# A change to a kernel

A Trainium2 kernel in raw Bass. Each change is traced through the code before it is run; then its result is given, and at the end why.

## The inputs

From the reference program:

~~~python
kernel_name = 'mk_vit_tower_cls_d2_tok_img256_r4_6039fd'
~~~

The reference program's inputs, by name, type and shape:

~~~text
x: float32 [32, 3, 128, 128]
cls_tok: float32 [1, 1, 64]
L0_tok_Wp: float32 [768, 64]
L0_tok_bp: float32 [64]
L0_tok_W1: float32 [2, 64]
L0_tok_b1: float32 [64]
L0_tok_W2: float32 [64, 64]
L0_tok_b2: float32 [64]
L0_attn_Wq: float32 [64, 512]
L0_attn_bq: float32 [512]
L0_attn_Wk: float32 [64, 512]
L0_attn_bk: float32 [512]
L0_attn_Wv: float32 [64, 512]
L0_attn_bv: float32 [512]
L0_attn_Wu: float32 [512, 64]
L0_attn_bu: float32 [64]
L0_ffn_Wr: float32 [64, 8]
L0_ffn_br: float32 [8]
L0_ffn_W1: float32 [8, 64, 64]
L0_ffn_b1: float32 [8, 64]
L0_ffn_g1: float32 [8, 64]
L0_ffn_be1: float32 [8, 64]
L0_ffn_m1: float32 [8, 64]
L0_ffn_v1: float32 [8, 64]
L0_ffn_W2: float32 [8, 64, 64]
L0_ffn_b2: float32 [8, 64]
L0_ffn_g2: float32 [8, 64]
L0_ffn_be2: float32 [8, 64]
L0_ffn_m2: float32 [8, 64]
L0_ffn_v2: float32 [8, 64]
L0_ffn_Wo: float32 [8, 64, 64]
L0_ffn_bo: float32 [8, 64]
L1_attn_p_ri: float32 [64, 2]
L1_attn_q_ri: float32 [64, 2]
L1_attn_lambda_ri: float32 [64, 2]
L1_attn_B_ri: float32 [64, 64, 2]
L1_attn_Ct_ri: float32 [64, 64, 2]
L1_attn_D: float32 [1, 1, 64]
L1_attn_log_step: float32 [64]
L1_ffn_gate_w: float32 [64, 8]
L1_ffn_gate_b: float32 [8]
L1_ffn_w1: float32 [8, 64, 256]
L1_ffn_b1: float32 [8, 256]
L1_ffn_w2: float32 [8, 256, 64]
L1_ffn_b2: float32 [8, 64]
~~~

## The kernel

This version passes the check below. Parts that the changes do not touch are left out, as marked.

~~~python
from contextlib import ExitStack
import numpy as np
import concourse.bass as bass
from concourse import mybir
B, CH, IMG, P = 32, 3, 128, 16
D = 64
NG = IMG // P
NPOS = NG * NG
L = NPOS + 1
KT = CH * P * P // 128
NH = 8
G = 4
GB = B // G
PAIRS = B // 2
NE = 8
EP = NE // 2
F = 256
CAP = -(-5 * B * L // (4 * NE))
SC = -(-CAP // 128)
SP = -(-CAP // SC)
SL = SC * SP
DROP = 1.0e6
LN_EPS, BN_EPS = 1e-5, 1e-3
RSC = 2.0 ** -24
KW = D + L + 1
BCH = [(0, 7), (7, 7), (14, 6), (20, 6), (26, 6)]
# ... lines 27 to 29 left out
ALU = mybir.AluOpType
ACT = mybir.ActivationFunctionType
X = mybir.AxisListType.X
def shape_constants():
    l = np.arange(L)
    tau = np.tan(np.pi * l / L)
    c128 = np.zeros((128, 128 + L + 128), np.float32)
    c128[:, :128] = np.eye(128)
    c128[:, 128:128 + L] = 2.0 * RSC * tau[None]
# ... lines 39 to 46 left out
    chained = np.tile((np.arange(B // 2) > 0) * 1.0, NE)
    first = np.tile(NE - np.arange(NE), B // 2)
    cl = np.concatenate([np.cos(ang) * used, np.sin(ang) * used, tau[:, None], tri], axis=1)
    cr = np.tile(np.concatenate([chained, first]), (L, 1))
    n = np.arange(NPOS)
    xy = np.stack([n // NG / (NG - 1), n % NG / (NG - 1), np.ones(NPOS)])
    sel = np.zeros((NE, EP, 128))
    for e in range(NE):
        sel[e, e // 2, 64 * (e % 2):64 * (e % 2) + 64] = 1.0
    return {"c128": c128, "cl": cl.astype(np.float32), "cr": cr.astype(np.float32), "cxy": xy.astype(np.float32),
            "csel": sel.reshape(NE, EP * 128).astype(np.float32)}
def build(nc, t, out):
    kd = nc.dram_tensor("kernel_windows", (L, D, L), F32, kind="Internal").ap()
    slots = nc.dram_tensor("expert_slots", (NE * SL, D), F32, kind="Internal").ap()
    yslots = nc.dram_tensor("expert_out", (NE * SL, D), F32, kind="Internal").ap()
    ctx = ExitStack()
    with ctx:
        def sb(name, shape, dt=F32):
            return ctx.enter_context(nc.sbuf_tensor(name, shape, dt))
        def sem(name):
            return ctx.enter_context(nc.semaphore(name))
        ps = ctx.enter_context(nc.psum_tensor("ps", [128, 8, 512], F32))
# ... lines 69 to 105 left out
        c128 = sb("c128_sb", [128, 128 + L + 128])
        ident, ttab, cmask = c128[:, 0:128], c128[:, 128:128 + L], c128[:, 128 + L:192 + L]
        ident2 = c128[:, 192 + L:]
        cl = sb("cl_sb", [L, 2 * KW + 1 + L])
# ... lines 110 to 141 left out
        wtmp = sb("wtmp", [128, 2, 32])
        zeros = sb("zeros", [128, 256])
        va, vb = sb("va", [128, 32, 2, 8]), sb("vb", [128, 32, 2, 8])
        ks = rs[0:L, 4864:4864 + 8 * D].rearrange("p (c h) -> p c h", c=8)
# ... lines 146 to 160 left out
        wb = sb("wb", [128, EP, L])
        bow = sb("bow", [L, D])
        gwa = sb("gwa", [L, NE])
        ra = rs[0:L, 0:1536].rearrange("p (a n) -> p a n", a=6)
        ohb = sb("ohb", [L, 256], BF16)
        rb = rs[0:L, 1536:1536 + 12 * B].rearrange("p (a b) -> p a b", a=12)
        ixs, ixg = sb("ixs", [128, PAIRS], U32), sb("ixg", [128, PAIRS], U32)
        crow = sb("crow", [L, 2, B], U32)
        ics, icg, cc = sb("ics", [B, 1], U32), sb("icg", [B, 1], U32), sb("cc", [B, 1])
        cp_ = sb("cp_", [128, PAIRS])
        cl_in, ft_part = sem("cl_in"), sem("ft_part")
        cst_in, tok_in, qkv_in, s4_in, cls_in = (sem(n) for n in ("cst_in", "tok_in", "qkv_in", "s4_in", "cls_in"))
        bn_in, ffn_in, moe_in = sem("bn_in"), sem("ffn_in"), sem("moe_in")
        x_in = [sem(f"x_in{i}") for i in range(2 * CH)]
        wp_in = sem("wp_in")
        w2_zero = sem("w2_zero")
        set_v, set_p = sem("set_v"), sem("set_p")
        wt_done, wt_cp, mn_done, mn_cp = sem("wt_done"), sem("wt_cp"), sem("mn_done"), sem("mn_cp")
        r_done, r_cp, pos_done, pos_cp = sem("r_done"), sem("r_cp"), sem("pos_done"), sem("pos_cp")
        bt_done, bt_cp = sem("bt_done"), sem("bt_cp")
        bn_done, bn_cp, bn_pow, bn_ok = sem("bn_done"), sem("bn_cp"), sem("bn_pow"), sem("bn_ok")
        vstep = sem("vstep")
        g_exp, g_outer, g_shift, g_sq, g_recip, g_prod = (sem(n) for n in (
            "g_exp", "g_outer", "g_shift", "g_sq", "g_recip", "g_prod"))
        g_den, vab_ok, kk_done, kk_cp, at_ok, kx_done, kx_ok = (sem(n) for n in (
            "g_den", "vab_ok", "kk_done", "kk_cp", "at_ok", "kx_done", "kx_ok"))
        kd_out, t_in, t_zero = sem("kd_out"), sem("t_in"), sem("t_zero")
        xr_ok, xt_done, xt_cv, xt_ca = sem("xr_ok"), sem("xt_done"), sem("xt_cv"), sem("xt_ca")
        emb_done, et_cp, lt_done, h0_ok = sem("emb_done"), sem("et_cp"), sem("lt_done"), sem("h0_ok")
        ln_mean, ln_vs, ln_cen, ln_pow, ln_u = (sem(n) for n in ("ln_mean", "ln_vs", "ln_cen", "ln_pow", "ln_u"))
        ut_done, ut_cp = sem("ut_done"), sem("ut_cp")
        z_done, z_cp, v_done, v_cp = sem("z_done"), sem("z_cp"), sem("v_done"), sem("v_cp")
        s_done, msk_ok, mx_ok, sub_ok, exp_ok, sum_ok, rc_ok, p_ok = (sem(n) for n in (
            "s_done", "msk_ok", "mx_ok", "sub_ok", "exp_ok", "sum_ok", "rc_ok", "p_ok"))
        pt_done, pt_cp, pv_done, bu_add, o_add = (sem(n) for n in ("pt_done", "pt_cp", "pv_done", "bu_add", "o_add"))
        ft_ok, lg_done, rt_exp, w_ok, wtt_done, wtt_cp, wb_done, wb_cp, bow_add = (sem(n) for n in (
            "ft_ok", "lg_done", "rt_exp", "w_ok", "wtt_done", "wtt_cp", "wb_done", "wb_cp", "bow_add"))
        l1_done, r1_ok, l2_done, r2_ok, wm_ok, l3_step, y3_cp, yt_done, y_add = (sem(n) for n in (
            "l1_done", "r1_ok", "l2_done", "r2_ok", "wm_ok", "l3_step", "y3_cp", "yt_done", "y_add"))
        cv_done, cv_add, cls_add = sem("cv_done"), sem("cv_add"), sem("cls_add")
        gt_done, gt_sub, gt_exp, oh_ok, pre_done, idx_ok, co_ok = (sem(n) for n in (
            "gt_done", "gt_sub", "gt_exp", "oh_ok", "pre_done", "idx_ok", "co_ok"))
        ixg_ok = sem("ixg_ok")
        z_out, sc_out, xe_one, w1_zero = sem("z_out"), sem("sc_out"), sem("xe_one"), sem("w1_zero")
        xb_in = [sem(f"xb_in{i}") for i in range(4)]
        xe_done, xe_cp, f1_done, f1_ca, f1_cv, f2_done, yb_ok, y_out = (sem(n) for n in (
            "xe_done", "xe_cp", "f1_done", "f1_ca", "f1_cv", "f2_done", "yb_ok", "y_out"))
        yg_in = [sem(f"yg_in{g}") for g in range(G)]
        yc_in, uc_in, hc_in, ic_in, icc_in = sem("yc_in"), sem("uc_in"), sem("hc_in"), sem("ic_in"), sem("icc_in")
        up_ok, hp_ok, fin_ok, o_out = sem("up_ok"), sem("hp_ok"), sem("fin_ok"), sem("o_out")
        def bank(i, n=512, rows=128, at=0):
            return ps[0:rows, i, at:at + n]
        def grp(x, g):
            return x[:, GB * g:GB * g + GB]
        def pairs_of(x, a, g=0, n=B):
            return x[:, GB * g + a:GB * g + n:2]
        def variances(i):
            return i + 1 if i <= 2 * G else i
        def turn_bank(i, q):
            return {2 * G - 2: 4 + q, 2 * G - 1: 5 + 2 * q}.get(i, q)
        def by_scalar(r):
            return r % 2 == 1 or (r >= 4 * CH and r % 4 == 2)
        def patches_moved(r, scalar):
            return sum(by_scalar(i) == scalar for i in range(r + 1))
        def move_patches(eng, r):
            c, k, g = r // 4, (r % 4) // 2, r % 2
            out_ = xt[:, 2 * (c % CH) + k, :, :, 4 * g:4 * g + 4].rearrange("p b y x -> p x (b y)")
            in_ = bank(r % 4).rearrange("p (x n) -> p x n", x=4)
            return eng.copy(out_, in_) if by_scalar(r) else eng.tensor_copy(out_, in_)
        block = ctx.enter_context(nc.Block())
        @block.sync
        def _(sp):
            for c in range(2 * CH):
                src = t["x"][16 * (c // CH):16 * (c // CH) + 16, c % CH].rearrange("b (g y) x -> b g (y x)", g=NG)
                if c >= NX:
                    sp.wait_ge(xr_ok, 2 * (c - NX + 1))
                q = 2048 * (c % NX)
                sp.dma_start(rx[:, q:q + 2048], src).then_inc(x_in[c], 16)
            sp.dma_start(cl[:, :], t["cl"]).then_inc(cl_in, 16)
            for j, name in enumerate(("v1", "g1", "b1", "m1", "be1", "v2", "g2", "b2", "m2", "be2")):
                sp.dma_start(bnr[EP * j:EP * j + EP, :],
                             t["L0_ffn_" + name].rearrange("(p e) h -> p (e h)", e=2)).then_inc(bn_in, 16)
            sp.wait_ge(set_p, N_SET_P)
            for q in range(NE * SC // 4):
                sp.dma_start(slots.rearrange("(p q c) d -> q p (c d)", p=SP, c=4)[q], zeros[0:SP, :]).then_inc(z_out, 16)
            sp.dma_start(wra[0:D, :], t["L0_ffn_Wr"]).then_inc(ffn_in, 16)
            sp.dma_start(wra[D:L, :], t["L0_ffn_br"].unsqueeze(0)).then_inc(ffn_in, 16)
            sp.dma_start(bof[:, :], t["L0_ffn_bo"]).then_inc(ffn_in, 16)
            sp.wait_ge(kk_done, 1)
            sp.dma_start(w1r[0:D, :, :], t["L0_ffn_W1"].rearrange("e d h -> d e h")).then_inc(ffn_in, 16)
            sp.dma_start(wof[:, :, :], t["L0_ffn_Wo"].rearrange("(p e) h d -> (e h) p d", e=2)).then_inc(ffn_in, 16)
            sp.dma_start(csel[:, :], t["csel"]).then_inc(ffn_in, 16)
            sp.wait_ge(w2_zero, 1)
            for q in range(2):
                sp.dma_start(w2f[D * q:D * q + D, :, D * q:D * q + D],
                             t["L0_ffn_W2"].rearrange("(p e) h k -> e h p k", e=2)[q]).then_inc(ffn_in, 16)
            sp.wait_ge(kx_ok, 1)
            windows = bass.AP(kx[:, :].tensor, kx[:, D:D + 1].offset, [kx[:, :].ap[0], [-1, D], [1, D]])
            sp.dma_start(kd[0:D, :, 0:D].rearrange("m h l -> h m l"), windows).then_inc(kd_out, 16)
            sp.dma_start(kd[D:L].rearrange("a h l -> h (a l)"), kx[:, D + 1:KW]).then_inc(kd_out, 16)
            sp.wait_ge(kd_out, 32)
            sp.dma_start(toep[0:D, :, 0:D], kd[0:D, :, 0:D]).then_inc(t_in, 16)
            sp.dma_start(toep[D:L, :, :], kd[D:L]).then_inc(t_in, 16)
            sp.wait_ge(pv_done, PAIRS)
            sp.dma_start(cr, t["cr"]).then_inc(moe_in, 16)
            sp.dma_start(gwa[0:D, :], t["L1_ffn_gate_w"]).then_inc(moe_in, 16)
            sp.dma_start(gwa[D:L, :], t["L1_ffn_gate_b"].unsqueeze(0)).then_inc(moe_in, 16)
            sp.wait_ge(w1_zero, 1)
            sp.dma_start(w1e[0:D, :, :], t["L1_ffn_w1"].rearrange("e d f -> d e f")).then_inc(moe_in, 16)
            sp.dma_start(w1e[D:L, :, :], t["L1_ffn_b1"].unsqueeze(0)).then_inc(moe_in, 16)
            sp.dma_start(w2e[:, :, :, :], t["L1_ffn_w2"].rearrange("e (f p) d -> p e f d", p=128)).then_inc(moe_in, 16)
            sp.dma_start(b2e[:, :, :], t["L1_ffn_b2"].partition_broadcast(128)).then_inc(moe_in, 16)
            sp.wait_ge(ln_u, 4 * G)
            sp.dma_start(uc, uu[D:L, :, :]).then_inc(uc_in, 16)
            sp.dma_start(hc, hh[D:L, :, :]).then_inc(hc_in, 16)
            sp.wait_ge(idx_ok, 5)
            sp.dma_start(ics[:, :], crow[D:L, 0, :]).then_inc(ic_in, 16)
            sp.wait_ge(ixg_ok, 3)
            sp.dma_start(icg[:, :], crow[D:L, 1, :]).then_inc(ic_in, 16)
            sp.wait_ge(co_ok, 1)
            sp.dma_start(cc[:, :], rb[D:L, 10, :]).then_inc(icc_in, 16)
            sp.wait_ge(sc_out, 16 * (PAIRS + 1))
            for q in range(4):
                n = NE // 4
                sp.dma_start(xb[0:SP, SC * n * q:SC * n * (q + 1), :].rearrange("p (e c) d -> p e (c d)", e=n),
                             slots[SL * n * q:SL * n * (q + 1), :].rearrange("(e p c) d -> p e (c d)", e=n, c=SC)[0:SP]
                             ).then_inc(xb_in[q], 16)
            for e in range(NE):
                sp.wait_ge(yb_ok, e + 1)
                sp.dma_start(yslots[SL * e:SL * e + SL, :].rearrange("(p c) d -> p (c d)", c=SC)[0:SP],
                             yb[0:SP, SC * e:SC * e + SC, :].rearrange("p c d -> p (c d)")).then_inc(y_out, 16)
            sp.wait_ge(fin_ok, 1)
            sp.dma_start(out[:, 0, :], hc).then_inc(o_out, 16)
            for c, (p0, n) in enumerate(OCH):
                sp.wait_ge(fin_ok, c + 2)
                for a in range(2):
                    sp.dma_start(out[2 * p0 + a:2 * (p0 + n):2, 1:L, :].rearrange("b l d -> l b d"),
                                 hp[D * a:D * a + D, p0:p0 + n, :]).then_inc(o_out, 16)
            sp.wait_ge(o_out, 16 * 9)
        @block.gpsimd
        def _(po):
            po.dma_start(cxy[:, :], t["cxy"]).then_inc(tok_in, 16)
            po.dma_start(w1t[0:2, :], t["L0_tok_W1"]).then_inc(tok_in, 16)
            po.dma_start(w1t[2:3, :], t["L0_tok_b1"].unsqueeze(0)).then_inc(tok_in, 16)
            po.dma_start(w2t[0:D, :], t["L0_tok_W2"]).then_inc(tok_in, 16)
            po.dma_start(w2t[D:L, :], t["L0_tok_b2"].unsqueeze(0)).then_inc(tok_in, 16)
            po.dma_start(bpt[:, :], t["L0_tok_bp"].unsqueeze(0)).then_inc(tok_in, 16)
            for n, (tile, value) in enumerate(((ones[:, :], 1.0), (rr[D:L, :], 1.0), (expo[:, :], -0.5),
                                (mm_[:, :, :], 0.0), (nn_[:, :, :, :], 0.0), (ut[D:128, :, :], 0.0),
                                (ut[D:L, :, :], 1.0), (zeros[:, :], 0.0),
                                (va[:, :, :, :], 0.0), (vb[:, :, :, :], 0.0))):
                po.memset(tile, value).then_inc(set_p, 1)
                po.wait_ge(set_p, n + 1)
            po.dma_start(hh[D:L, :, :], t["cls_tok"].rearrange("a b d -> (a b) d").broadcast_to([B, D]).unsqueeze(0)
                         ).then_inc(cls_in, 16)
            po.dma_start(bub[:, :], t["L0_attn_bu"].partition_broadcast(L)).then_inc(cls_in, 16)
            for r, name in ((lam, "lambda"), (pri, "p"), (qri, "q")):
                for q in range(2):
                    po.dma_start(r[D * q:D * q + D, :], t[f"L1_attn_{name}_ri"]).then_inc(s4_in, 16)
            for q in range(2):
                po.dma_start(lsb[D * q:D * q + D, :],
                             t["L1_attn_log_step"][32 * q:32 * q + 32].partition_broadcast(D)).then_inc(s4_in, 16)
            for q, name in enumerate(("B", "Ct")):
                po.dma_start(bct[:, q], t[f"L1_attn_{name}_ri"].rearrange("(a h) n r -> h a n r", a=2)).then_inc(s4_in, 16)
            po.dma_start(dcol[:, :], t["L1_attn_D"].rearrange("a b h -> (a b h)").unsqueeze(1)).then_inc(s4_in, 16)
            def centre(i):
                po.wait_ge(ln_mean, i + 1)
                g = i % G
                if i >= 3 * G:
                    po.wait_ge(cv_done, 4)
                elif i >= G:
                    po.wait_ge(ut_done, 2 * (i - G) + 2)
                po.tensor_tensor(grp(uu, g), grp(hh, g), lmean[:, GB * i:GB * i + GB, :].broadcast_to([L, GB, D]),
                                 ALU.subtract).then_inc(ln_cen, 1)
            def root(i, n):
                po.wait_ge(ln_vs, variances(i))
                v = slice(GB * i, GB * (i + n))
                po.tensor_tensor(lrs[:, v, 0], lvs[:, v, 0], expo[0:L, 0:GB * n], ALU.pow).then_inc(ln_pow, 1)
            def norm(p):
                po.wait_ge(rc_ok, p + 1)
                if p >= 2:
                    po.wait_ge(pt_done, p - 1)
                po.tensor_tensor(pp[p % 2].rearrange("p (h j) -> p h j", h=NH),
                                 sx[p % 3].rearrange("p (h j) -> p h j", h=NH),
                                 rc[:, p % 3].unsqueeze(2).broadcast_to([128, NH, 64]), ALU.mult).then_inc(p_ok, 1)
            def bias_u(g):
                po.wait_ge(ln_cen, g + 1)
                po.wait_ge(cls_in, 32)
                po.tensor_tensor(grp(hh, g), grp(hh, g), bub[:, :].unsqueeze(1).broadcast_to([L, GB, D]),
                                 ALU.add).then_inc(bu_add, 1)
# ... lines 351 to 362 left out
                    po.wait_ge(kk_done, 1)
                    po.memset(w2f[:, :, :], 0.0).then_inc(w2_zero, 1)
                    po.wait_ge(w2_zero, 1)
                    po.memset(w1r[D:128, :, :], 0.0).then_inc(w2_zero, 1)
                    po.wait_ge(w2_zero, 2)
                if p < PAIRS:
                    norm(p)
                if 1 <= p <= 8:
                    po.wait_ge(g_recip, p)
                    v = slice(4 * (p - 1), 4 * p)
                    po.tensor_tensor(g_winv[:, v], g_w[:, v], g_inv[:, v], ALU.mult).then_inc(g_prod, 1)
                if p == 8:
                    po.wait_ge(bn_cp, 3)
                    for i in range(2):
                        po.tensor_tensor(bna[:, 2 * i, :], bn[:, 5 * i, :], expo[:, 0:EP], ALU.pow).then_inc(bn_pow, 1)
                if p in CENTRE2:
                    centre(G + CENTRE2.index(p))
                    root(G + CENTRE2.index(p), 1)
            po.wait_ge(wb_cp, 2)
            for g in range(G):
                po.wait_ge(ln_cen, G + g + 1)
                po.tensor_tensor(grp(hh, g), grp(hh, g), bow[:, :].unsqueeze(1).broadcast_to([L, GB, D]),
                                 ALU.add).then_inc(bow_add, 1)
            po.wait_ge(bow_add, G)
            po.memset(xe[D:128, :, :], 0.0).then_inc(xe_one, 1)
            po.wait_ge(xe_one, 1)
            po.memset(xe[D:L, :, :], 1.0).then_inc(xe_one, 1)
            po.wait_ge(xe_one, 2)
            po.memset(w1e[D:128, :, :], 0.0).then_inc(w1_zero, 1)
            po.wait_ge(w1_zero, 1)
            for i, n in ((2 * G, 2), *((j, 1) for j in range(2 * G + 2, 4 * G))):
                if i not in (3 * G - 1, 3 * G + 1):
                    centre(i)
                if n == 2:
                    centre(i + 1)
                root(i, n)
            po.wait_ge(z_out, 16 * NE * SC // 4)
            for c in range(PAIRS):
                if c % (PAIRS // 2) == 0:
                    po.wait_ge(up_ok, G * (2 * c // PAIRS + 1))
                    po.wait_ge(idx_ok, 4 * c // PAIRS + 2)
                po.indirect_dma_start(out=slots, out_offset=bass.IndirectOffsetOnAxis(ap=ixs[:, c:c + 1], axis=0),
                                      in_=up[:, c, :], in_offset=None, bounds_check=NE * SL - 1,
                                      oob_is_err=False).then_inc(sc_out, 16)
            po.wait_ge(uc_in, 16)
            po.wait_ge(ic_in, 32)
            po.indirect_dma_start(out=slots, out_offset=bass.IndirectOffsetOnAxis(ap=ics[:, :], axis=0),
                                  in_=uc, in_offset=None, bounds_check=NE * SL - 1,
                                  oob_is_err=False).then_inc(sc_out, 16)
            po.wait_ge(y_out, 16 * NE)
            po.indirect_dma_start(out=yc, out_offset=None, in_=yslots,
                                  in_offset=bass.IndirectOffsetOnAxis(ap=icg[:, :], axis=0),
                                  bounds_check=NE * SL - 1, oob_is_err=False).then_inc(yc_in, 16)
            for c in range(PAIRS):
                po.indirect_dma_start(out=yg[:, c, :], out_offset=None, in_=yslots,
                                      in_offset=bass.IndirectOffsetOnAxis(ap=ixg[:, c:c + 1], axis=0),
                                      bounds_check=NE * SL - 1, oob_is_err=False).then_inc(yg_in[max(i for i in range(4) if OCH[i][0] <= c)], 16)
        @block.scalar
        def _(sc):
            sc.dma_start(c128[:, :], t["c128"]).then_inc(cst_in, 16)
            sc.dma_start(wp[:, :, :], t["L0_tok_Wp"].rearrange("(k p) d -> p k d", p=128)).then_inc(wp_in, 16)
            for w, n in zip(wqkv, "qkv"):
                sc.dma_start(w[0:D, :], t[f"L0_attn_W{n}"]).then_inc(qkv_in, 16)
                sc.dma_start(w[D:L, :], t[f"L0_attn_b{n}"].unsqueeze(0)).then_inc(qkv_in, 16)
            sc.dma_start(wu[:, :, :], t["L0_attn_Wu"].rearrange("(h e) d -> e h d", h=NH)).then_inc(qkv_in, 16)
            def patches(c):
                for r in range(4 * c, 4 * c + 4):
                    if by_scalar(r):
                        sc.wait_ge(xt_done, r + 1)
                        move_patches(sc, r).then_inc(xt_ca, 1)
            def embedded(a):
                sc.wait_ge(emb_done, a + 1)
                sc.copy(et[:, a, :], bank(4)).then_inc(et_cp, 1)
            def turned(i, attention):
                for q in range(2):
                    sc.wait_ge(ut_done, 2 * i + q + 1)
                    if i == 0 and q == 0:
                        sc.wait_ge(set_p, N_SET_P)
                    b0 = GB * (i % G) + 4 * q
                    src = bank(turn_bank(i, q), 4 * L, D).rearrange("p (b l) -> p b l", b=4)
                    if attention:
                        sc.copy(ut[0:D, b0:b0 + 4, 1:L], src[:, :, 0:D])
                        sc.copy(ut[0:D, b0:b0 + 4, 0:1], src[:, :, D:L]).then_inc(ut_cp, 1)
                    else:
                        sc.copy(ut[0:D, b0:b0 + 4, :], src).then_inc(ut_cp, 1)
            def keys(g, h):
                sc.wait_ge(z_done, NH * g + h + 1)
                sc.copy(zz[g][:, :, h, :], bank(h % 2).rearrange("p (b j) -> p b j", b=GB)).then_inc(z_cp, 1)
            def values(g, q):
                sc.wait_ge(v_done, 4 * g + q + 1)
                b0 = GB * g + 2 * q
                sc.copy(vv[:, b0:b0 + 2].rearrange("p b h d -> p (b h d)"), bank(2)).then_inc(v_cp, 1)
            def expo_(p):
                sc.wait_ge(sub_ok, p + 1)
                sc.activation(sx[p % 3], sx[p % 3], ACT.Exp, scale=float(D) ** -0.5).then_inc(exp_ok, 1)
            def ptcopy(p):
                sc.wait_ge(pt_done, p + 1)
                if p >= 2:
                    sc.wait_ge(pv_done, p - 1)
                sc.copy(pt[p % 2], bank(5)).then_inc(pt_cp, 1)
            def relu1(k):
                sc.wait_ge(l1_done, k + 1)
                if k >= 2:
                    sc.wait_ge(l2_done, k - 1)
                if k == 0:
                    sc.wait_ge(bn_ok, 2)
                    sc.wait_ge(pv_done, 12)
                n = BCH[k // EP][1] * L
                sc.activation(h1[k % 2][:, 0:n], bank(k % 2, n), ACT.Relu, bias=bna[:, 1, k % EP:k % EP + 1],
                              scale=bna[:, 0, k % EP:k % EP + 1]).then_inc(r1_ok, 1)
            def relu2(k):
                sc.wait_ge(l2_done, k + 1)
                if k == 4:
                    sc.wait_ge(pv_done, PAIRS)
                if k >= 8:
                    sc.wait_ge(wm_ok, k - 7)
                n = BCH[k // EP][1] * L
                sc.activation(h2[k % 8][:, 0:n], bank(2 + k % 2, n), ACT.Relu, bias=bna[:, 3, k % EP:k % EP + 1],
                              scale=bna[:, 2, k % EP:k % EP + 1]).then_inc(r2_ok, 1)
            def mixed(c):
                sc.wait_ge(l3_step, 2 * (c + 1))
                if c >= 2:
                    sc.wait_ge(yt_done, c - 1)
                n = BCH[c][1] * L
                sc.copy(y3[c % 2][:, 0:n], bank(4 + c % 2, n)).then_inc(y3_cp, 1)
            steps = EP * len(BCH)
            def experts(k):
                if k < steps:
                    relu1(k)
                if 1 <= k <= steps:
                    relu2(k - 1)
                if k in (2, 5):
                    turned(2 * G - (2 if k == 2 else 1), False)
                if k == 7:
                    sc.wait_ge(rt_exp, 1)
                    sc.activation(rt[:, 8:16], bank(6, NE, L), ACT.Exp, bias=rt[:, 0:1],
                                  accum_out=rt[:, 1:2]).then_inc(rt_exp, 1)
                if k in STEP3[1::2]:
                    mixed(STEP3[1::2].index(k))
# ... lines 502 to 513 left out
            sc.activation(g_inv, g_w, ACT.Square).then_inc(g_sq, 1)
            turned(0, True)
            for q in range(4):
                keys(0, 2 * q)
                keys(0, 2 * q + 1)
                values(0, q)
            for p in range(PAIRS + 2):
                g, r = p // 4 + 1, p % 4
                prep = g < G
                if prep and r == 0:
                    turned(g, True)
                if prep:
                    keys(g, 2 * r)
# ... lines 527 to 535 left out
                if p in TURN2:
                    turned(G + TURN2.index(p), False)
            for k in range(2, STEP3[-1] + 1):
                experts(k)
# ... lines 540 to 545 left out
            def gate_exp(s):
                sc.wait_ge(gt_sub, s + 1)
                e_ = ra[:, 0, 128 * s:128 * s + 128]
                sc.activation(e_, e_, ACT.Exp).then_inc(gt_exp, 1)
            def rows(g):
                for a in range(2):
                    sc.copy(up[D * a:D * a + D, 4 * g:4 * g + 4, :],
                            pairs_of(uu[0:D], a, g, GB)).then_inc(up_ok, 1)
            turned(2 * G, False)
            rows(0)
            turned(2 * G + 1, False)
            rows(1)
            gate_exp(0)
            for g in (2, 3):
                turned(2 * G + g, False)
            for g in (2, 3):
                rows(g)
            gate_exp(1)
            for a in range(2):
                sc.copy(hp[D * a:D * a + D, :, :], pairs_of(hh[0:D], a)).then_inc(hp_ok, 1)
            sc.wait_ge(xe_one, 2)
            for e in range(NE + 1):
                if e < NE:
# ... lines 569 to 576 left out
        def _(ve):
            steps = [0]
            def chain(ins):
                ins.then_inc(vstep, 1)
                steps[0] += 1
                ve.wait_ge(vstep, steps[0])
            def mean(i):
                g = i % G
                v = slice(GB * i, GB * i + GB)
                for b in range(GB):
                    m = ve.bn_stats(bst[:, i, b, :], hh[:, GB * g + b, :])
                chain(m)
                chain(ve.tensor_tensor(lsum[:, v, :], bst[:, i, :, 1:3], bst[:, i, :, 4:6], ALU.add))
                ve.tensor_scalar(lmean[:, v, 0], lsum[:, v, 0], 0.5, None, ALU.mult).then_inc(ln_mean, 1)
            def var(i, n=1):
                v = slice(GB * i, GB * (i + n))
                half_mean = bst[:, i:i + n, :, :].rearrange("p i b s -> p (i b) s")
                chain(ve.tensor_tensor(ldif[:, v, 0], half_mean[:, :, 1], half_mean[:, :, 4], ALU.subtract))
                chain(ve.scalar_tensor_tensor(lsqd[:, v, 0], ldif[:, v, 0], D / 4.0, ldif[:, v, 0], ALU.mult, ALU.mult))
                chain(ve.tensor_tensor(lsqd[:, v, 0], lsqd[:, v, 0], lsum[:, v, 1], ALU.add))
                ve.tensor_scalar(lvs[:, v, 0], lsqd[:, v, 0], 1.0 / D, LN_EPS, ALU.mult, ALU.add).then_inc(ln_vs, 1)
            def own_centre(i):
                ve.tensor_tensor(grp(uu, i % G), grp(hh, i % G),
                                 lmean[:, GB * i:GB * i + GB, :].broadcast_to([L, GB, D]),
                                 ALU.subtract).then_inc(ln_cen, 1)
            def scale(i):
                ve.wait_ge(ln_pow, variances(i))
                ve.wait_ge(ln_cen, i + 1)
                ve.tensor_tensor(grp(uu, i % G), grp(uu, i % G),
                                 lrs[:, GB * i:GB * i + GB, :].broadcast_to([L, GB, D]), ALU.mult).then_inc(ln_u, 1)
            def rearranged(c):
                ve.wait_ge(x_in[c], 16)
                if c >= 2:
                    ve.wait_ge(xt_done, 4 * (c - 1))
                for k in range(2):
                    ve.tensor_copy(xr[c % 2][:, k].rearrange("p g (y x) -> p g y x", y=8),
                                   ximg[:, c % NX, 8 * k:8 * k + 8, :].rearrange("p y (g x) -> p g y x", g=NG)
                                   ).then_inc(xr_ok, 1)
            def patches(c):
                for r in range(4 * c, 4 * c + 4):
                    if not by_scalar(r):
                        ve.wait_ge(xt_done, r + 1)
                        move_patches(ve, r).then_inc(xt_cv, 1)
            def tokens(g):
                ve.wait_ge(lt_done, g + 1)
                if g == 0:
                    ve.wait_ge(pos_cp, 1)
                    ve.wait_ge(cls_in, 32)
                ve.tensor_tensor(grp(hh[0:NPOS], g), bank(5 - g % 2, 512, NPOS).rearrange("p (b d) -> p b d", b=GB),
                                 posb[:, :].unsqueeze(1).broadcast_to([NPOS, GB, D]), ALU.add).then_inc(h0_ok, 1)
                ve.wait_ge(h0_ok, g + 1)
# ... lines 628 to 713 left out
            def by_head(x):
                return x.rearrange("p (h j) -> p h j", h=NH)
            def rowmax(p):
                ve.wait_ge(s_done, p + 1)
                if p >= 3:
                    ve.wait_ge(p_ok, p - 2)
                ve.tensor_tensor(by_head(sx[p % 3]), by_head(bank(3 + p % 2)),
                                 cmask.unsqueeze(1).broadcast_to([128, NH, 64]), ALU.add).then_inc(msk_ok, 1)
                ve.wait_ge(msk_ok, p + 1)
                ve.tensor_reduce(mx[:, p % 3], by_head(sx[p % 3]), X, ALU.max).then_inc(mx_ok, 1)
                ve.wait_ge(mx_ok, p + 1)
                ve.tensor_tensor(by_head(sx[p % 3]), by_head(sx[p % 3]),
                                 mx[:, p % 3].unsqueeze(2).broadcast_to([128, NH, 64]), ALU.subtract).then_inc(sub_ok, 1)
            def rowsum(p):
                ve.wait_ge(exp_ok, p + 1)
                ve.tensor_reduce(mx[:, p % 3], by_head(sx[p % 3]), X, ALU.add).then_inc(sum_ok, 1)
                ve.wait_ge(sum_ok, p + 1)
                ve.reciprocal(rc[:, p % 3], mx[:, p % 3]).then_inc(rc_ok, 1)
            def attended(g):
                ve.wait_ge(pv_done, 4 * (g + 1))
                ve.wait_ge(bu_add, g + 1)
                for a in range(2):
                    h = pairs_of(hh[0:NPOS], a, g, GB)
                    ve.tensor_tensor(h, h, ps[D * a:D * a + D, 7, 0:256].rearrange("p (b d) -> p b d", d=D),
                                     ALU.add).then_inc(o_add, 1)
                ve.wait_ge(o_add, 2 * g + 2)
            def feature(g):
                ve.wait_ge(ut_cp, 2 * (G + g) + 2)
                ve.tensor_reduce(fpart[:, :, g], grp(ut[0:L], g).rearrange("p b l -> p l b"), X, ALU.add).then_inc(ft_part, 1)
            def batch_norm(part):
                if part == 0:
# ... lines 745 to 747 left out
                    for i in range(2):
                        ve.tensor_scalar(bn[:, 5 * i], bn[:, 5 * i], BN_EPS, None, ALU.add).then_inc(bn_cp, 1)
                else:
                    ve.wait_ge(bn_pow, 2)
                    for i in range(2):
# ... lines 753 to 758 left out
            def tt(dst, x, y, op):
                chain(ve.tensor_tensor(dst, x, y, op))
            def at_roots(part):
# ... lines 762 to 777 left out
                elif part == 1:
# ... lines 779 to 785 left out
                    tt(a_[6], a_[6], a_[4], ALU.mult)
                else:
                    tt(a_[5], k_[0], a_[5], ALU.subtract)
                    tt(a_[6], k_[1], a_[6], ALU.subtract)
# ... lines 790 to 823 left out
            ve.wait_ge(lg_done, 1)
            ve.tensor_reduce(rt[:, 0:1], bank(6, NE, L), X, ALU.max, negate=True).then_inc(rt_exp, 1)
            ve.wait_ge(rt_exp, 2)
            chain(ve.reciprocal(rt[:, 2:3], rt[:, 1:2]))
# ... lines 828 to 833 left out
            def weigh(k):
                ve.wait_ge(r2_ok, k + 1)
                if k >= 4:
                    ve.wait_ge(l3_step, (k - 4) // 2 + 1)
                if k == 0:
                    ve.wait_ge(wb_cp, 2)
                nb = BCH[k // EP][1]
                ve.tensor_tensor(h2w[k % 4][:, 0:nb * L].rearrange("p (b l) -> p b l", b=nb),
                                 h2[k % 8][:, 0:nb * L].rearrange("p (b l) -> p b l", b=nb),
                                 wb[:, k % EP].unsqueeze(1).broadcast_to([128, nb, L]), ALU.mult).then_inc(wm_ok, 1)
            def fed(c):
                b0, nb = BCH[c]
                ve.wait_ge(yt_done, c + 1)
                if c == 0:
                    ve.wait_ge(bow_add, G)
                ve.tensor_tensor(hh[:, b0:b0 + nb], hh[:, b0:b0 + nb],
                                 bank(6 + c % 2, nb * D, L).rearrange("p (b d) -> p b d", b=nb),
                                 ALU.add).then_inc(y_add, 1)
                ve.wait_ge(y_add, c + 1)
            for k in range(EP * len(BCH) + 4):
                if k < EP * len(BCH):
                    weigh(k)
                if k == 2:
# ... lines 857 to 898 left out
            HB = B // 2
            def be(x):
                return x.rearrange("p (b e) -> p b e", e=NE)
            def eb(x):
                return x.rearrange("p (e b) -> p b e", b=HB)
            def over(x):
                return x.unsqueeze(2).broadcast_to([L, HB, NE])
# ... lines 906 to 971 left out
            def guarded(h, y, probability, ok, r1, r2):
                chain(ve.tensor_tensor(y, y, probability, ALU.mult))
                chain(ve.tensor_scalar(ok, y, 0.0, 0.0, ALU.mult, ALU.is_equal))
                chain(ve.tensor_scalar(r1, y, 0.0, 1.0e4, ALU.is_gt, ALU.mult))
                chain(ve.tensor_scalar(r2, y, 0.0, -1.0e4, ALU.is_lt, ALU.mult))
                chain(ve.tensor_tensor(r1, r1, r2, ALU.add))
                chain(ve.copy_predicated(r1, ok, y))
                ve.tensor_tensor(h, h, r1, ALU.add).then_inc(fin_ok, 1)
# ... lines 980 to 991 left out
        def _(pe):
            def turn_patches(c):
                for k in range(2):
                    pe.wait_ge(xr_ok, 2 * c + k + 1)
                    for g in range(2):
                        r = 4 * c + 2 * k + g
                        if r >= 4:
                            pe.wait_ge(xt_ca if by_scalar(r - 4) else xt_cv, patches_moved(r - 4, by_scalar(r - 4)))
                        for x in range(4):
                            m = pe.transpose(bank(r % 4, 128, 128, 128 * x), xr[c % 2][:, k, 4 * g + x, :], ident)
                        m.then_inc(xt_done, 1)
            def embed(a):
                pe.wait_ge(xt_cv, patches_moved(12 * a + 11, False))
                pe.wait_ge(xt_ca, patches_moved(12 * a + 11, True))
                if a:
                    pe.wait_ge(h0_ok, 2)
                for k in range(KT):
                    for q in range(2):
                        m = pe.matmul(ps[D * q:D * q + D, 4, :], wp[:, k, :],
                                      xt[:, k, GB * q:GB * q + GB].rearrange("p b y x -> p (b y x)"),
                                      start=(k == 0), stop=(k == KT - 1))
                m.then_inc(emb_done, 1)
            def turn_tokens(g):
                pe.wait_ge(et_cp, g // 2 + 1)
                if g >= 2:
                    pe.wait_ge(h0_ok, g - 1)
                q = D * (g % 2)
                for b in range(GB):
                    m = pe.transpose(bank(5 - g % 2, D, NPOS, D * b), et[q:q + D, g // 2, NPOS * b:NPOS * b + NPOS],
                                     ident[q:q + D, q:q + D])
                m.then_inc(lt_done, 1)
            def turn_norm(i):
                pe.wait_ge(ln_u, i + 1)
                for q in range(2):
                    for j in range(4):
                        m = pe.transpose(bank(turn_bank(i, q), L, D, L * j), uu[:, GB * (i % G) + 4 * q + j, :],
                                         ident[0:L, 0:L])
                    m.then_inc(ut_done, 1)
            def keys(g, h):
                if h >= 2:
                    pe.wait_ge(z_cp, NH * g + h - 1)
                else:
                    pe.wait_ge(ut_cp, 2 * g + 2)
                pe.matmul(bank(h % 2), mm_[:, h, :], grp(ut, g)[:, :, 0:D],
                          start=True, stop=True).then_inc(z_done, 1)
            def values(g, q):
                if 4 * g + q >= 1:
                    pe.wait_ge(v_cp, 4 * g + q)
                for b in range(2):
                    for a in range(2):
                        m = pe.matmul(ps[D * a:D * a + D, 2, 256 * b:256 * b + 256],
                                      ut[:, GB * g + 2 * q + b, 0:D],
                                      nn_[:, a].rearrange("p h d -> p (h d)"), start=True, stop=True)
                m.then_inc(v_done, 1)
            pe.wait_ge(cst_in, 16)
# ... lines 1047 to 1052 left out
            pe.wait_ge(set_p, 2)
            pe.matmul(bank(6, NPOS, D), w1t[:, :], cxy[:, :], start=True, stop=True).then_inc(r_done, 1)
            pe.wait_ge(r_cp, 1)
            pe.matmul(bank(7, D, NPOS), rr[:, :], w2t[:, :], start=True, stop=False)
            pe.matmul(bank(7, D, NPOS), ones[:, :], bpt[:, :], start=False, stop=True).then_inc(pos_done, 1)
            for g in range(2):
                turn_tokens(g)
# ... lines 1060 to 1062 left out
            pe.wait_ge(pos_cp, 1)
            pe.wait_ge(xt_cv, patches_moved(23, False))
            pe.wait_ge(xt_ca, patches_moved(23, True))
            for i in range(6):
                for j in range(4):
                    h = 4 * (i % 2) + j
                    m = pe.transpose(bank(WTB[i], L, D, L * j), wqkv[i // 2][:, D * h:D * h + D], ident[0:L, 0:L])
                m.then_inc(wt_done, 1)
            pe.wait_ge(s4_in, 16 * N_S4)
            pe.wait_ge(h0_ok, 1)
            for i in range(4):
                m = pe.transpose(bank(5, 32, 128, 32 * i),
                                 bct[:, i // 2, :, :, i % 2].rearrange("p a n -> p (a n)"), ident[0:32, 0:32])
            m.then_inc(bt_done, 1)
            embed(1)
            pe.wait_ge(wt_cp, 6)
            for h in range(NH):
                m = pe.matmul(bank(6 + h // 4, L, L, L * (h % 4)), wt[1][:, h, :], wt[0][:, h, :], start=True, stop=True)
                if h % 4 == 3:
                    m.then_inc(mn_done, 1)
            for h in range(NH):
                m = pe.matmul(bank(2, D, L, D * h), wt[2][:, h, :], wu[:, h, :], start=True, stop=True)
            m.then_inc(mn_done, 1)
            turn_norm(0)
# ... lines 1087 to 1094 left out
            def scores(p):
                if p == 0:
                    pe.wait_ge(h0_ok, G)
                if p >= 2:
                    pe.wait_ge(msk_ok, p - 1)
                pe.wait_ge(z_cp, NH * (p // 4) + NH)
                for a in range(2):
                    b = 2 * p + a
                    m = pe.matmul(ps[D * a:D * a + D, 3 + p % 2, :], ut[:, b, 1:L],
                                  zz[b // GB][:, b % GB].rearrange("p h j -> p (h j)"), start=True, stop=True)
                m.then_inc(s_done, 1)
            def turn_probs(p):
                pe.wait_ge(p_ok, p + 1)
                if p >= 1:
                    pe.wait_ge(pt_cp, p)
                for j in range(4):
                    m = pe.transpose(bank(5, 128, 128, 128 * j), pp[p % 2][:, 128 * j:128 * j + 128], ident)
                m.then_inc(pt_done, 1)
            def attend(p):
                pe.wait_ge(pt_cp, p + 1)
                pe.wait_ge(v_cp, p + 1)
                if p % 4 == 0 and p:
                    pe.wait_ge(o_add, p // 2)
                for j in range(4):
                    for a in range(2):
                        m = pe.matmul(ps[D * a:D * a + D, 7, D * (p % 4):D * (p % 4) + D],
                                      pt[p % 2][:, 128 * j + D * a:128 * j + D * a + D],
                                      vv[:, 2 * p + a, j, :], start=(j == 0), stop=(j == 3))
                m.then_inc(pv_done, 1)
            def layer1(k):
                if k >= 2:
                    pe.wait_ge(r1_ok, k - 1)
                b0, nb = BCH[k // EP]
                a = k % EP
                pe.wait_ge(ut_cp, 2 * G + (b0 + nb - 1) // 4 + 1)
                pe.matmul(bank(k % 2, nb * L), w1r[:, 2 * a:2 * a + 2, :].rearrange("p e h -> p (e h)"),
                          ut[:, b0:b0 + nb].rearrange("p b l -> p (b l)"), start=True, stop=True).then_inc(l1_done, 1)
            def layer2(k):
                pe.wait_ge(r1_ok, k + 1)
                if k == 0:
                    pe.wait_ge(v_cp, 4 * G)
                    pe.wait_ge(msk_ok, PAIRS - 1)
                if k >= 2:
                    pe.wait_ge(r2_ok, k - 1)
                n = BCH[k // EP][1] * L
                pe.matmul(bank(2 + k % 2, n), w2f[:, k % EP, :], h1[k % 2][:, 0:n],
                          start=True, stop=True).then_inc(l2_done, 1)
            def layer3(k):
                pe.wait_ge(wm_ok, k + 1)
                c, a = k // EP, k % EP
                if a == 1 and c >= 2:
                    pe.wait_ge(y3_cp, c - 1)
                n = BCH[c][1] * L
                for q in range(2):
                    m = pe.matmul(ps[D * q:D * q + D, 4 + c % 2, 0:n], wof[:, a - 1 + q, :],
                                  h2w[(k - 1 + q) % 4][:, 0:n], start=(a == 1), stop=(a == EP - 1))
                m.then_inc(l3_step, 1)
            def turn_mixed(c):
                pe.wait_ge(y3_cp, c + 1)
                if c >= 2:
                    pe.wait_ge(y_add, c - 1)
                if c < 2:
                    pe.wait_ge((kx_ok, wb_cp)[c], c + 1)
                for b in range(BCH[c][1]):
                    m = pe.matmul(bank(6 + c % 2, D, L, D * b), y3[c % 2][:, L * b:L * b + L], ident2,
                                  start=True, stop=True)
                m.then_inc(yt_done, 1)
            def experts(k):
                if k < EP * len(BCH):
                    layer1(k)
                if 1 <= k <= EP * len(BCH):
                    layer2(k - 1)
                if k == 2:
                    turn_norm(2 * G - 2)
                if k == 5:
                    pe.wait_ge(o_add, 2 * G)
                    pe.wait_ge(ut_cp, 4 * G - 2)
                    turn_norm(2 * G - 1)
                if k == 7:
                    pe.wait_ge(ft_ok, 1)
                    pe.wait_ge(kk_cp, 1)
                    pe.matmul(bank(6, NE, L), feat[:, :], wra[:, :], start=True, stop=True).then_inc(lg_done, 1)
                if k == 8:
                    pe.wait_ge(w_ok, 1)
                    pe.transpose(bank(6, L, NE), rt[:, 16:24], ident[0:L, 0:L]).then_inc(wtt_done, 1)
                    pe.wait_ge(wtt_cp, 1)
                    for a in range(EP):
                        pe.matmul(bank(7, L, 128, L * a), csel[:, 128 * a:128 * a + 128], wtt[:, :], start=True, stop=True)
                    pe.matmul(bank(7, D, L, EP * L), wtt[:, :], bof[:, :], start=True, stop=True).then_inc(wb_done, 1)
                if k == 9:
                    pe.wait_ge(at_ok, 1)
                    pe.wait_ge(wtt_cp, 1)
                    pe.matmul(bank(6, KW, D), kt_[:, 8, :], cosx, start=True, stop=False)
                    pe.matmul(bank(6, KW, D), kt_[:, 9, :], sinx, start=False, stop=True).then_inc(kx_done, 1)
                if k in STEP3:
                    layer3(2 * STEP3.index(k) + 1)
                if k - 1 in STEP3[1::2]:
                    turn_mixed(STEP3[1::2].index(k - 1))
            for p in range(PAIRS + 2):
# ... lines 1194 to 1199 left out
                    scores(p)
                if prep:
                    keys(g, 2 * r)
                if p == PAIRS:
                    pe.wait_ge(bn_ok, 2)
                    pe.wait_ge(ffn_in, 16 * N_FFN)
                    pe.wait_ge(w2_zero, 2)
                    pe.wait_ge(ut_cp, 2 * (G + 2))
                if p >= PAIRS:
                    experts(p - PAIRS)
                if p >= 2:
                    turn_probs(p - 2)
                if prep:
                    keys(g, 2 * r + 1)
                    values(g, r)
                if p == 1:
                    pe.wait_ge(bn_in, 160)
                    pe.transpose(bank(6, 40), bnr[:, :], ident[0:40, 0:40]).then_inc(bn_done, 1)
                if 11 <= p < 14:
                    if p == 11:
                        pe.wait_ge(vab_ok, 6)
                        pe.wait_ge(g_prod, 8)
                        pe.wait_ge(bn_cp, 1)
                    for h in range(11 * (p - 11), min(32, 11 * (p - 10))):
                        pe.matmul(bank(6, 16, L, 16 * h), g_inv[:, h, :], va[:, h].rearrange("p a c -> p (a c)"),
                                  start=True, stop=False)
                        m = pe.matmul(bank(6, 16, L, 16 * h), g_winv[:, h, :], vb[:, h].rearrange("p a c -> p (a c)"),
                                      start=False, stop=True)
                    if p == 13:
                        m.then_inc(kk_done, 1)
                if p >= 2:
                    attend(p - 2)
                if p in TURN2:
                    i = TURN2.index(p)
                    if i == 0:
                        pe.wait_ge(z_cp, NH * G)
                    else:
                        pe.wait_ge(ut_cp, 2 * (G + i))
                    turn_norm(G + i)
            pe.wait_ge(msk_ok, PAIRS)
            pe.wait_ge(pt_cp, PAIRS)
            for k in range(2, STEP3[-1] + 2):
                experts(k)
            pe.wait_ge(ln_u, 3 * G)
            pe.wait_ge(t_in, 32)
            pe.wait_ge(t_zero, 1)
            pe.wait_ge(r2_ok, EP * len(BCH))
            for q in range(4):
                for j in range(8):
                    for a in range(2):
                        h = 16 * q + 8 * a + j
                        m = pe.matmul(ps[D * a:D * a + D, q, B * j:B * j + B], toep[:, h, 0:NPOS], uu[:, :, h],
                                      start=True, stop=True)
                m.then_inc(cv_done, 1)
            pe.wait_ge(cv_add, 8)
            pe.wait_ge(y_add, len(BCH))
            pe.wait_ge(moe_in, 16 * 7)
            def turn_last(g):
                if g:
                    pe.wait_ge(ut_cp, 2 * (2 * G + g))
                pe.wait_ge(ln_u, 3 * G + g + 1)
                for q in range(2):
                    for j in range(4):
                        m = pe.transpose(bank(q, L, D, L * j), uu[:, GB * g + 4 * q + j, :], ident[0:L, 0:L])
                    m.then_inc(ut_done, 1)
            def gate(g):
                pe.wait_ge(ut_cp, 2 * (2 * G + g) + 2)
                for b in range(GB):
                    m = pe.matmul(bank(6 + g // 2, NE, L, NE * (GB * (g % 2) + b)), ut[0:L, GB * g + b, :], gwa[:, :],
                                  start=True, stop=True)
                if g % 2:
                    m.then_inc(gt_done, 1)
            def queue(s):
                pe.wait_ge(oh_ok, s + 1)
                hot = ohb[:, 128 * s:128 * s + 128]
                pe.matmul(bank(2 + 2 * s, 128, L), tribf[:, :], hot, start=True, stop=True).then_inc(pre_done, 1)
                pe.matmul(bank(3 + 2 * s, 128, L), onebf[:, :], hot, start=True, stop=True).then_inc(pre_done, 1)
            pe.wait_ge(set_v, 2)
            for g in range(G):
                turn_last(g)
                if g == G - 1:
                    queue(0)
                gate(g)
            queue(1)
            pe.wait_ge(idx_ok, 5)
            pe.wait_ge(co_ok, 1)
            def turn_slots(e):
                pe.wait_ge(xb_in[e // (NE // 4)], 16)
                if e >= 2:
                    pe.wait_ge(xe_cp, e - 1)
                for c in range(SC):
                    m = pe.transpose(bank(e % 2, SP, D, SP * c), xb[0:SP, SC * e + c, :], ident[0:SP, 0:SP])
                m.then_inc(xe_done, 1)
            def up_(e):
                pe.wait_ge(xe_cp, e + 1)
                for f in range(2):
                    if e:
                        pe.wait_ge(f1_cv if f else f1_ca, e)
                    pe.matmul(bank(2 + f, SL), w1e[:, e, 128 * f:128 * f + 128], xe[:, e, :],
                              start=True, stop=True).then_inc(f1_done, 1)
            def down(e):
                pe.wait_ge(f1_ca, e + 1)
                pe.wait_ge(f1_cv, e + 1)
                if e >= 2:
                    pe.wait_ge(yb_ok, e - 1)
                for c in range(SC):
                    for f in range(2):
                        m = pe.matmul(bank(4 + e % 2, D, SP, D * c), hm[e % 2][:, f, SP * c:SP * c + SP],
                                      w2e[:, e, f, :], start=(f == 0), stop=(f == 1))
                m.then_inc(f2_done, 1)
            for e in range(NE + 2):
                if e < NE:
                    turn_slots(e)
                if 1 <= e <= NE:
                    up_(e - 1)
                if e >= 2:
                    down(e - 2)
WTB = (0, 1, 2, 3, 6, 7)
STEP3 = (10, 11, 13, 14, 15, 17, 18, 20, 21, 22)
OCH = ((0, 5), (5, 5), (10, 4), (14, 2))
CENTRE2 = (5, 9, 15, 17)
TURN2 = (13, 14)
NX = 5
N_S4, N_FFN, N_SET_P = 11, 8, 10
_INS = ["x", "cls_tok", "L0_tok_Wp", "L0_tok_bp", "L0_tok_W1", "L0_tok_b1", "L0_tok_W2", "L0_tok_b2",
        "L0_attn_Wq", "L0_attn_bq", "L0_attn_Wk", "L0_attn_bk", "L0_attn_Wv", "L0_attn_bv", "L0_attn_Wu",
        "L0_attn_bu", "L0_ffn_Wr", "L0_ffn_br", "L0_ffn_W1", "L0_ffn_b1", "L0_ffn_g1", "L0_ffn_be1",
        "L0_ffn_m1", "L0_ffn_v1", "L0_ffn_W2", "L0_ffn_b2", "L0_ffn_g2", "L0_ffn_be2", "L0_ffn_m2",
        "L0_ffn_v2", "L0_ffn_Wo", "L0_ffn_bo", "L1_attn_p_ri", "L1_attn_q_ri", "L1_attn_lambda_ri",
        "L1_attn_B_ri", "L1_attn_Ct_ri", "L1_attn_D", "L1_attn_log_step", "L1_ffn_gate_w",
        "L1_ffn_gate_b", "L1_ffn_w1", "L1_ffn_b1", "L1_ffn_w2", "L1_ffn_b2"]
def kernel(**inputs):
    import concourse.bacc as bacc
    from concourse.bass_utils import run_bass_kernel_spmd
    nc = bacc.Bacc("TRN2", target_bir_lowering=False, num_devices=1)
    arrays, tensors = {}, {}
    for name in _INS:
# ... lines 1337 to 1339 left out
    for key, a in arrays.items():
        tensors[key[3:]] = nc.dram_tensor(key, a.shape, mybir.dt.from_np(a.dtype), kind="ExternalInput").ap()
    out = nc.dram_tensor("out", (B, L, D), F32, kind="ExternalOutput").ap()
# ... lines 1343 to 1346 left out
~~~

## The check

Each version is built for the chip and then run in the instruction-level simulator with its race detector on. The run must end, and the outputs must be finite and agree with the reference within bounds. A version can fail by a data race, a semaphore race, a deadlock, NaN or inf, wrong values, a read of memory that it has not written, or a refusal by the build. The simulator fills memory that was never written with NaN and refuses most reads of bytes that still belong to an earlier tile.

## Change 1, to the kernel above

~~~diff
--- before.py
+++ after.py
@@ -201,7 +201,7 @@
         gt_done, gt_sub, gt_exp, oh_ok, pre_done, idx_ok, co_ok = (sem(n) for n in (
             "gt_done", "gt_sub", "gt_exp", "oh_ok", "pre_done", "idx_ok", "co_ok"))
         ixg_ok = sem("ixg_ok")
-        z_out, sc_out, xe_one, w1_zero = sem("z_out"), sem("sc_out"), sem("xe_one"), sem("w1_zero")
+        z_out, sc_near, sc_out, xe_one, w1_zero = sem("z_out"), sem("sc_near"), sem("sc_out"), sem("xe_one"), sem("w1_zero")
         xb_in = [sem(f"xb_in{i}") for i in range(4)]
         xe_done, xe_cp, f1_done, f1_ca, f1_cv, f2_done, yb_ok, y_out = (sem(n) for n in (
             "xe_done", "xe_cp", "f1_done", "f1_ca", "f1_cv", "f2_done", "yb_ok", "y_out"))
@@ -279,7 +279,8 @@
             sp.dma_start(icg[:, :], crow[D:L, 1, :]).then_inc(ic_in, 16)
             sp.wait_ge(co_ok, 1)
             sp.dma_start(cc[:, :], rb[D:L, 10, :]).then_inc(icc_in, 16)
-            sp.wait_ge(sc_out, 16 * (PAIRS + 1))
+            sp.wait_ge(sc_near, 16)
+            sp.wait_ge(sc_out, 16 * PAIRS)
             for q in range(4):
                 n = NE // 4
                 sp.dma_start(xb[0:SP, SC * n * q:SC * n * (q + 1), :].rearrange("p (e c) d -> p e (c d)", e=n),
@@ -403,7 +404,7 @@
                     po.wait_ge(idx_ok, 4 * c // PAIRS + 2)
                 po.indirect_dma_start(out=slots, out_offset=bass.IndirectOffsetOnAxis(ap=ixs[:, c:c + 1], axis=0),
                                       in_=up[:, c, :], in_offset=None, bounds_check=NE * SL - 1,
-                                      oob_is_err=False).then_inc(sc_out, 16)
+                                      oob_is_err=False).then_inc(sc_near if c == PAIRS - 3 else sc_out, 16)
             po.wait_ge(uc_in, 16)
             po.wait_ge(ic_in, 32)
             po.indirect_dma_start(out=slots, out_offset=bass.IndirectOffsetOnAxis(ap=ics[:, :], axis=0),
@@ -1240,10 +1241,14 @@
             pe.wait_ge(pt_cp, PAIRS)
             for k in range(2, STEP3[-1] + 2):
                 experts(k)
+            def keep_warm(b, n):
+                for _ in range(n):
+                    pe.matmul(bank(b, 256), ident, zeros[:, :], start=True, stop=True)
+            pe.wait_ge(r2_ok, EP * len(BCH))
+            keep_warm(2, 7)
             pe.wait_ge(ln_u, 3 * G)
             pe.wait_ge(t_in, 32)
             pe.wait_ge(t_zero, 1)
-            pe.wait_ge(r2_ok, EP * len(BCH))
             for q in range(4):
                 for j in range(8):
                     for a in range(2):
@@ -1283,6 +1288,8 @@
             queue(1)
             pe.wait_ge(idx_ok, 5)
             pe.wait_ge(co_ok, 1)
+            pe.wait_ge(sc_near, 16)
+            keep_warm(0, 6)
             def turn_slots(e):
                 pe.wait_ge(xb_in[e // (NE // 4)], 16)
                 if e >= 2:
~~~

### Trace

1. The diff, hunk by hunk.
- Hunk 1 adds the semaphore `sc_near`.
- Hunk 2 replaces sync's wait `sc_out >= 16 * (PAIRS + 1)` with `sc_near >= 16` and `sc_out >= 16 * PAIRS`.
- Hunk 3 routes the increment of scatter c == PAIRS - 3 = 13 to `sc_near`.
- Hunk 4 adds `keep_warm`. It moves the `r2_ok` wait ahead of the `ln_u`, `t_in` and `t_zero` waits. It then issues 7 matmuls into bank 2, columns 0:256.
- Hunk 5 adds PE's wait `sc_near >= 16` and 6 matmuls into bank 0, columns 0:256.

2. Scatter counts. B = 32, so PAIRS = 16. The loop runs c = 0..15. Trips 0, 1, ..., 12, 14 and 15 increment `sc_out`, which is 15 DMAs. Trip 13 increments `sc_near`. The class-row scatter still ends `.then_inc(sc_out, 16)`. The total on `sc_out` is 15 * 16 + 16 = 256, and the new wait asks for 16 * 16 = 256. `sc_near` totals 16 and the wait asks for 16. Sync therefore still waits for all 17 scatters before it reads `slots`.

3. Can another increment meet either wait early? The Trainium skill's DMA page says that only the full count proves landing, and that DMAs sharing a semaphore may fill each other's counts. `sc_out` is waited on only at its grand total, so no partial mixture meets it. `sc_near` has a single incrementing DMA, so 16 means that DMA is complete. The count is sound on both. Whether a left-out line also waits on `sc_out` cannot be seen. Every printed use is accounted for.

4. Does PE's wait on `sc_near` close a cycle? Scatter 13 is issued after `z_out`, `up_ok >= G * 2 = 8` and `idx_ok >= 4 * 8 // 16 + 2 = 4`. The eight `up_ok` come from scalar's `rows(0..3)`, two each. Those follow `turned(2*G + g)`, which needs `ut_done` from PE's `turn_last(0..3)`. These precede the new wait. `idx_ok` is already required at 5 by PE just before. Gpsimd's centring and roots depend on `cv_done` and on vector steps that PE has fed earlier. No scatter needs `xe_done` or anything PE does after the new wait, so there is no cycle.

5. Does the earlier `r2_ok` wait close a cycle? It asks for EP * len(BCH) = 4 * 5 = 20. `relu2(19)` runs in scalar's `experts(20)`. It needs `l2_done` 20 from PE's `experts(20)`, and `wm_ok >= 12`. `weigh(11)` needs `l3_step >= (11 - 4) // 2 + 1 = 4`. PE's loop runs k = 2..22, so `layer2(19)` and all ten `layer3` calls are issued before this point. Nothing in `relu2` needs a convolution, so exchanging the waits is harmless for progress.

6. Is bank 2 free at `keep_warm(2, 7)`? The last tenants of banks 2 and 3 are `layer2(k)` outputs `bank(2 + k % 2, n)`, read by `relu2(k)`. The last on bank 2 is k = 18, and `r2_ok >= 20` covers its read. Earlier tenants include `values` (read by scalar with `v_cp`, waited on at `4 * G` in `layer2(0)`) and the weight and image transposes of the start. Layer 3 uses banks 4 and 5, and `turn_mixed` uses 6 and 7. With `r2_ok` placed ahead of the warm matmuls, no reader is on bank 2. Had the wait stayed in its old place, `relu2(18)` would be exposed; the hunk moves it first.

7. The convolution then writes bank 2 at q = 2 with `start=True`, on the same engine. The TensorE page says matmuls start and complete in program order. The zeros stored first are overwritten over all 8 * 32 = 256 columns and both partition halves (a = 0, 1). `has_written` bits set by the warm matmuls do not matter, because each convolution matmul starts its own group and none accumulates later. Both streams have operands starting at partition 0, so row-tile starts do not differ. Vector reads bank 2 only behind `cv_done`.

8. Is bank 0 free at `keep_warm(0, 6)`? Convolution contents of banks 0 to 3 were released by `pe.wait_ge(cv_add, 8)`. `turn_last(3)` wrote banks 0 and 1 and scalar's `turned(11)` reads them. `gate(3)` waits `ut_cp >= 2 * (8 + 3) + 2 = 24`, which is both copies of i = 11. The gate uses 6 and 7, and the queue uses 2 to 5. `turn_slots(0)` then writes bank 0 from the same engine in order, and `xe_done` is incremented by its own last transpose, so scalar or vector cannot read before it. Its transposes are single-shot and do not add to the zeros.

9. Are the operands written and legal? `ident` is `c128[:, 0:128]`, covered by `pe.wait_ge(cst_in, 16)`. `zeros` is [128, 256] fp32, the eighth gpsimd memset. PE's direct wait is only `set_p >= 2`, so is the read ordered? Scalar's `turned(0, True)` waits `set_p >= N_SET_P = 10` before it increments `ut_cp`, and PE's `keys` waits on `ut_cp`. The memset therefore precedes both warm groups. Other printed accesses to `zeros` are DMA reads, so no writer collides.

10. Shapes: K = 128, M = 128, N = 256, fp32, output 1024 bytes inside a 2 KiB bank, both inputs in SBUF. That is legal. The products are 0 * 1 and 0 * 0, hence finite.

11. Resources. The printed semaphores come to about 141 before the change, against the 256 on the core, of which some are reserved, so one more fits. No SBUF or PSUM tile is added. The name `sc_near` is defined before all three uses, and `keep_warm` is defined in the PE block before both calls.

12. Weighing. The riskiest new access is the warm write into bank 2 while scalar may still read `layer2` output. The moved `pe.wait_ge(r2_ok, EP * len(BCH))` closes it. The bank 0 write is closed by `ut_cp >= 24` in `gate(3)` and by `cv_add >= 8`. The semaphore split keeps the total of 17 completions. What remains is an unseen line that touches `sc_out` or `zeros`. The forecast is a pass.

Verdict before the run: it passes the check (chance of passing: 92 in 100).

### Result

The version passed the check.

## Why change 1 passed

A near version failed with a semaphore race:

~~~text
SemaphoreRace: PE (I-3286) waits for semaphore $213 sc_out >= 208, which can be met by Pool (I-362) (incremented it to 16), Pool (I-365) (incremented it to 32), Pool (I-368) (incremented it to 48), Pool (I-371) (incremented it to 64), Pool (I-374) (incremented it to 80), Pool (I-377) (incremented it to 96), Pool (I-380) (incremented it to 112), Pool (I-383) (incremented it to 128), Pool (I-388) (incremented it to 144), Pool (I-391) (incremented it to 160), Pool (I-394) (incremented it to 176), Pool (I-397) (incremented it to 192), Pool (I-400) (incremented it to 208) and also by Pool (I-374) (incremented it to 80), Pool (I-377) (incremented it to 96), Pool (I-380) (incremented it to 112), Po [cut]
~~~

From that version to this one:

~~~diff
--- before.py
+++ after.py
@@ -202,5 +202,5 @@
             "gt_done", "gt_sub", "gt_exp", "oh_ok", "pre_done", "idx_ok", "co_ok"))
         ixg_ok = sem("ixg_ok")
-        z_out, sc_out, xe_one, w1_zero = sem("z_out"), sem("sc_out"), sem("xe_one"), sem("w1_zero")
+        z_out, sc_near, sc_out, xe_one, w1_zero = sem("z_out"), sem("sc_near"), sem("sc_out"), sem("xe_one"), sem("w1_zero")
         xb_in = [sem(f"xb_in{i}") for i in range(4)]
         xe_done, xe_cp, f1_done, f1_ca, f1_cv, f2_done, yb_ok, y_out = (sem(n) for n in (
@@ -280,5 +280,6 @@
             sp.wait_ge(co_ok, 1)
             sp.dma_start(cc[:, :], rb[D:L, 10, :]).then_inc(icc_in, 16)
-            sp.wait_ge(sc_out, 16 * (PAIRS + 1))
+            sp.wait_ge(sc_near, 16)
+            sp.wait_ge(sc_out, 16 * PAIRS)
             for q in range(4):
                 n = NE // 4
@@ -404,5 +405,5 @@
                 po.indirect_dma_start(out=slots, out_offset=bass.IndirectOffsetOnAxis(ap=ixs[:, c:c + 1], axis=0),
                                       in_=up[:, c, :], in_offset=None, bounds_check=NE * SL - 1,
-                                      oob_is_err=False).then_inc(sc_out, 16)
+                                      oob_is_err=False).then_inc(sc_near if c == PAIRS - 3 else sc_out, 16)
             po.wait_ge(uc_in, 16)
             po.wait_ge(ic_in, 32)
@@ -1288,6 +1289,6 @@
             pe.wait_ge(idx_ok, 5)
             pe.wait_ge(co_ok, 1)
-            pe.wait_ge(sc_out, 16 * (PAIRS - 3))
-            keep_warm(0, 5)
+            pe.wait_ge(sc_near, 16)
+            keep_warm(0, 6)
             def turn_slots(e):
                 pe.wait_ge(xb_in[e // (NE // 4)], 16)
~~~

The weak place is a PE wait placed part-way through the 17 scatters into `slots`. PE now runs `pe.wait_ge(sc_near, 16)`. Only the scatter with `c == PAIRS - 3`, trip 13, increments `sc_near`, so one DMA alone can meet that wait.

The near version had `pe.wait_ge(sc_out, 16 * (PAIRS - 3))`, that is 208 or thirteen increments, while all 17 scatters incremented `sc_out`. The message lists the thirteen increments from I-362 to I-400, then a second set starting at I-374. I-374 is the fifth of 17, so the second set is likely the last thirteen; the text is cut there.

The rule comes from the message and agrees with the Trainium skill's DMA page: DMAs in flight that share a semaphore can fill each other's counts, so a partial count identifies no particular DMA.

Sync's split waits stay sound. `sc_near` totals 16. `sc_out` totals 15 * 16 + 16 = 256 = `16 * PAIRS`, so every increment is needed, and all 17 scatters have landed before `slots` is read.

On a chip. No chip run of this version is shown, and a pass in the simulator leaves that open.

The trace in hindsight. The forecast was right. Steps 2 and 3 decided it: grand totals on both semaphores and a single DMA on `sc_near`.

Step 5 is false in "PE's loop runs k = 2..22": `range(2, STEP3[-1] + 2)` is range(2, 24), so k = 2..23.

Step 6 is false in "Had the wait stayed in its old place, `relu2(18)` would be exposed". `layer3(19)` already waits `wm_ok` >= 20, and `weigh(19)` waits `r2_ok` >= 20, so both reads were finished before `keep_warm`. Step 12 repeats this by crediting the moved wait alone.

The pass settles, for the simulator, the doubts about unseen uses of `sc_out` and `zeros`.

To carry over. When a wait is added part-way through a run of DMAs sharing one semaphore, check whether other DMAs in flight could supply that count; if one DMA gets its own semaphore, recount the total that remains on the old one.
